# A change to a kernel

A Trainium2 kernel in raw Bass. Each change is traced through the code before it is run; then its result is given, and at the end why.

## The inputs

From the reference program:

~~~python
kernel_name = 'mk_audio_tower_d1_tok_audfeat256_r4_bad35e'
~~~

The reference program's inputs, by name, type and shape:

~~~text
x: float32 [64, 4, 256]
L0_tok_W1: float32 [64, 4]
L0_tok_b1: float32 [64]
L0_tok_W2: float32 [64, 64]
L0_tok_b2: float32 [64]
L0_tok_W3: float32 [64, 4]
L0_tok_b3: float32 [64]
L0_tok_W4: float32 [64, 64]
L0_tok_b4: float32 [64]
L0_attn_Wq: float32 [64, 64]
L0_attn_bq: float32 [64]
L0_attn_Wk: float32 [64, 64]
L0_attn_bk: float32 [64]
L0_attn_Wv: float32 [64, 64]
L0_attn_bv: float32 [64]
L0_attn_Wg: float32 [64, 192]
L0_attn_bg: float32 [192]
L0_attn_input_bias: float32 [64]
L0_attn_norm_scale: float32 [64]
L0_ffn_Wr: float32 [64, 8]
L0_ffn_br: float32 [8]
L0_ffn_W1: float32 [8, 64, 64]
L0_ffn_b1: float32 [8, 64]
L0_ffn_g1: float32 [8, 64]
L0_ffn_be1: float32 [8, 64]
L0_ffn_m1: float32 [8, 64]
L0_ffn_v1: float32 [8, 64]
L0_ffn_W2: float32 [8, 64, 64]
L0_ffn_b2: float32 [8, 64]
L0_ffn_g2: float32 [8, 64]
L0_ffn_be2: float32 [8, 64]
L0_ffn_m2: float32 [8, 64]
L0_ffn_v2: float32 [8, 64]
L0_ffn_Wo: float32 [8, 64, 64]
L0_ffn_bo: float32 [8, 64]
~~~

## The kernel

This version passes the check below. Parts that the changes do not touch are left out, as marked.

~~~python
from contextlib import ExitStack
import concourse.bass as bass
from concourse import mybir
F32 = mybir.dt.float32
ALU = mybir.AluOpType
ACT = mybir.ActivationFunctionType
AX_X = mybir.AxisListType.X
P = 128
D = 64
T = 256
NB = 64
GB = 8
SB = GB // 2
G = NB // GB
PC = SB * T
HC = PC // 2
C = 128
REF = 0.45
# ... lines 19 to 34 stand in the diff
def build(nc, x, tok_W1, tok_b1, tok_W2, tok_b2, tok_W3, tok_b3, tok_W4, tok_b4, Wq, bq, Wk, bk, Wv, bv,
          Wg, bg, input_bias, norm_scale, Wr, br, W1, b1, g1, be1, m1, v1, W2, b2, g2, be2, m2, v2, Wo, bo, out):
    with ExitStack() as ctx:
        def sb(name, shape):
            return ctx.enter_context(nc.sbuf_tensor(name, shape, F32))
        def sem(name):
            return ctx.enter_context(nc.semaphore(name))
        ident = sb("ident", [P, P])
        mean_mat = sb("mean_mat", [P, P])
        center_mat = sb("center_mat", [P, P])
# ... lines 45 to 51 stand in the diff
        fw1 = sb("fw1", [P, EP, P])
# ... lines 53 to 60 left out
        col2 = sb("col2", [P, 8])
# ... lines 62 to 65 left out
        HH = sb("HH", [P, NB // 2 * T])
# ... lines 67 to 78 stand in the diff
        LF_UT = sb("LF_UT", [P, PC])
        LI = sb("LI", [P, PC])
        NN = sb("NN", [P, PC])
        K = sb("K", [P, PC])
        H2_4 = sb("H2_4", [P, PC])
# ... lines 84 to 90 stand in the diff
        ends = sb("ends", [P, GB])
        lam = sb("lam", [P, GB])
        SQL = sb("SQL", [P, PC])
        RSL = sb("RSL", [P, PC])
        zeros = sb("zeros", [P, C])
        wide_f = sb("wide_f", [P, 2])
# ... lines 97 to 111 stand in the diff
        wb = NN[:, :].rearrange("p (t c) -> p t c", t=2)
# ... lines 113 to 119 left out
        TBALL = ctx.enter_context(nc.psum_tensor("TB", [P, 2048], F32))
# ... lines 121 to 130 stand in the diff
        def hs(h):
            return slice(HC * h, HC * h + HC)
        def tc(j):
            return slice(512 * j, 512 * j + 512)
        def rowsof(ap, c=T):
            return ap.rearrange("p (n c) -> p n c", c=c)
        def hh(a, h):
            return HH[:, bass.ds(a * PC + HC * h, HC)]
        def xn2(a, h):
            return XN2[:, bass.ds(a * PC + HC * h, HC)]
        def col(name):
            i = ROWS.index(name)
            return cols[:, i:i + 1]
# ... lines 144 to 155 stand in the diff
        mask_ready = sem("mask_ready")
        mats = sem("mats")
        setup_mm = sem("setup_mm")
        setup_out = sem("setup_out")
        derived = sem("derived")
# ... lines 161 to 166 left out
        rows_out = sem("rows_out")
# ... lines 168 to 174 stand in the diff
            "o_abs", "o_exp", "o_log", "sp_out", "ee_out", "et_out",
# ... lines 176 to 184 left out
        def after(engine, semaphore, count):
            if not isinstance(count, int) or count > 0:
                engine.wait_ge(semaphore, count)
        range_min, range_mm, range_all, wide_ready = (sem(n) for n in ("range_min", "range_mm", "range_all", "wide_ready"))
        feat_cleared, hr_cleared = sem("feat_cleared"), sem("hr_cleared")
# ... lines 190 to 192 left out
        def settle(engine, it, mix, att, late):
# ... lines 194 to 200 stand in the diff
            engine.wait_ge(wide_ready, 1)
            wide = engine.value_load(wide_i[:, :], min_val=0, max_val=1)
            with engine.If(wide != 0):
# ... lines 204 to 210 left out
                if again:
# ... lines 212 to 236 stand in the diff
                    sp.dma_start(wproj[half[h], i, :], w).then_inc(att_loaded, 16)
# ... lines 238 to 240 left out
            for dst, vs in ((v_rows, (v1, v2)), (g_rows, (g1, g2))):
                for i, v in enumerate(vs):
# ... lines 243 to 257 stand in the diff
                    sp.wait_ge(b["tr_out"], 2 * g + f + 1)
# ... lines 259 to 262 left out
            for f in range(2):
                sp.wait_ge(stored[f], 64 * G)
# ... lines 265 to 277 stand in the diff
            nc.gpsimd.memset(ones_row[:, :], 1.0).then_inc(cleared, 1)
# ... lines 279 to 300 left out
            def turn(it, att, late, plain=False):
# ... lines 302 to 310 left out
                if att:
                    pool.wait_ge(s["m_out"], SB * a + SB)
# ... lines 313 to 321 stand in the diff
                    nc.gpsimd.tensor_tensor(LI[:, :], LI[:, :], NC_[:, :], ALU.add).then_inc(s["ar_out"], 1)
# ... lines 323 to 349 left out
            def clear_feat():
# ... lines 351 to 358 stand in the diff
                after(pool, b["res"], 2 * F - 3)
# ... lines 360 to 362 left out
        def _(act):
            act.wait_ge(w_cleared, 1)
            for h in range(2):
                act.dma_start(w2_raw[half[h], D * h:D * h + D], tok_W2).then_inc(mix_loaded, 16)
# ... lines 367 to 395 stand in the diff
                        act.wait_ge(ahead["l1_mm"], 2 * (done + i) + k + 1)
# ... lines 397 to 404 left out
            def turn(it, mix, att, late, plain=False):
# ... lines 406 to 408 left out
                last_late = it == G + 1 and not plain
# ... lines 410 to 424 stand in the diff
                        nc.scalar.activation(SQL[:, hs(h)], HR[:, hs(h)], ACT.Square).then_inc(s["sqo_out"], 1)
# ... lines 426 to 432 stand in the diff
                        nc.scalar.activation(RS_FS[:, hs(h)], QB[h][:, :], ACT.Ln, bias=TOK_EPS)\
                            .then_inc(s["rs_ln"], 1)
                    for h in range(2):
                        act.wait_ge(s["rs_ln"], 2 * a + h + 1)
                        nc.scalar.activation(RS_FS[:, hs(h)], RS_FS[:, hs(h)], ACT.Exp, scale=-0.5)\
# ... lines 438 to 456 stand in the diff
                        nc.scalar.activation(LI[:, hs(h)], QB[h][:, :], ACT.Tanh, bias=bias_i, scale=0.1)\
# ... lines 458 to 472 left out
                if late:
                    for h in range(2):
                        act.wait_ge(s["rr_ln"], 2 * l + h + 1)
# ... lines 476 to 482 stand in the diff
                        nc.scalar.activation(V[:, hs(h)], QB[2 + h][:, :], ACT.Identity, bias=col("bv"))\
# ... lines 484 to 488 left out
# ... lines 489 to 502 stand in the diff
                        nc.scalar.activation(SQL[:, hs(h)], QB[2 + h][:, :], ACT.Square).then_inc(s["sq2_out"], 1)
# ... lines 504 to 511 left out
                if att:
# ... lines 513 to 518 left out
                    nc.scalar.activation(SQ[:, :], SQ[:, :], ACT.Ln, bias=1.0).then_inc(s["o_log"], 1)
# ... lines 520 to 526 stand in the diff
                        nc.scalar.activation(RSL[:, hs(h)], QB[2 + h][:, :], ACT.Ln, bias=TOK_EPS)\
# ... lines 528 to 532 left out
                if last:
# ... lines 534 to 546 stand in the diff
                        nc.scalar.activation(NN[:, hs(h)], QB[2 + h][:, :], ACT.Square).then_inc(s["den_sq"], 1)
# ... lines 548 to 553 left out
                if att:
# ... lines 555 to 567 stand in the diff
# ... lines 568 to 593 left out
        def _(pe):
            pe.wait_ge(id_ready, 2)
            for _ in range(N_WARM):
                pe.matmul(QB[0][:, 0:P], ident[:, :], ident[:, :], start=True, stop=True)
# ... lines 598 to 617 stand in the diff
# ... lines 618 to 648 left out
            def values(a, n):
# ... lines 650 to 653 left out
                for c, w in ((0, T), (1, C)):
                    for k in range(2):
                        mm = pe.matmul(QB[n][half[k], T * c:T * c + w],
# ... lines 657 to 668 stand in the diff
# ... lines 669 to 689 left out
            def turn(it, mix, att, late, plain=False):
                a, l = it - 1, it - 2
                gm, ga, gl = (it - G, a - G, l - G) if plain else (it, a, l)
                last = it == G and not plain
# ... lines 694 to 715 stand in the diff
                        pe.wait_ge(s["sq_out"], 2 * a + h + 1)
                        pe.matmul(QB[h][:, :], mean_mat[:, :], SQ[:, hs(h)], start=True, stop=True)\
# ... lines 718 to 725 stand in the diff
                        pe.matmul(QB[2 + h][:, :], mean_mat[:, :], SQL[:, hs(h)], start=True, stop=True)\
                            .then_inc(s["rms_mm"], 1)
# ... lines 728 to 746 stand in the diff
                    scores(a, (0, 1))
                    scores(a, (2, 3))
# ... lines 749 to 755 stand in the diff
                            pe.wait_ge(s["at_out"], GB * a + 3 + h)
# ... lines 757 to 762 left out
# ... lines 763 to 769 stand in the diff
# ... lines 770 to 774 left out
# ... lines 775 to 781 stand in the diff
                        pe.wait_ge(s["at_out"], GB * a + 6 + h + 1)
# ... lines 783 to 795 left out
                if att and plain:
                    for h in range(2):
                        with pe.Fori(0, D) as j:
# ... lines 799 to 801 left out
# ... lines 802 to 818 stand in the diff
# ... lines 819 to 824 left out
# ... lines 825 to 831 stand in the diff
# ... lines 832 to 887 left out
        def _(dve):
            for m, v in ((mean_mat, 1.0 / D), (sum_mat, 1.0)):
                for h in range(2):
                    nc.vector.memset(m[half[h], D * h:D * h + D], v).then_inc(mats, 1)
                    nc.vector.memset(m[half[h], D * (1 - h):D * (1 - h) + D], 0.0).then_inc(mats, 1)
# ... lines 893 to 921 stand in the diff
                    nc.vector.tensor_tensor(AT[:, SB * (bb % 2) + bb // 2, :], QB[SCORE_BANK[bb]][:, 0:3 * C], causal[:, :], ALU.mult)\
                        .then_inc(s["at_out"], 1)
            def turn(it, mix, att, late, plain=False):
                a, l = it - 1, it - 2
                gm, ga, gl = (it - G, a - G, l - G) if plain else (it, a, l)
# ... lines 927 to 942 stand in the diff
# ... lines 943 to 945 left out
                if late:
                    dve.wait_ge(s["xn2_out"], 2 * l)
                    for h in range(2):
                        dve.wait_ge(s["den_out"], l + 1)
                        dve.wait_ge(s["rms_mm"], 2 * l + h + 1)
# ... lines 951 to 957 stand in the diff
# ... lines 958 to 961 left out
                        nc.vector.tensor_scalar(K[:, hs(h)], QB[2 + h][:, :], col("bk"), 1.0 / 8.0, ALU.add,
                                                ALU.mult).then_inc(s["k_out"], 1)
                    for h in range(2):
                        dve.wait_ge(s["proj_mm"], 12 * a + 6 + h + 1)
                        nc.vector.tensor_scalar(Q[:, hs(h)], QB[h][:, :], col("bq"), None, ALU.add)\
# ... lines 967 to 970 left out
                    nc.vector.scalar_tensor_tensor(out=LF_UT[:, :], in0=LF_UT[:, :], scalar=0.0, in1=SQ[:, :],
                                                   op0=ALU.min, op1=ALU.subtract).then_inc(s["lf_out"], 1)
# ... lines 973 to 982 stand in the diff
                        nc.vector.scalar_tensor_tensor(out=hh(gl, h), in0=RSL[:, hs(h)], scalar=out_scale,
# ... lines 984 to 990 stand in the diff
# ... lines 991 to 1007 left out
                if att and plain:
# ... lines 1009 to 1015 stand in the diff
                        nc.vector.tensor_copy(xn2(gl, h), QB[2 + h][:, :]).then_inc(s["xc2_out"], 1)
# ... lines 1017 to 1023 stand in the diff
                                                   op0=ALU.max, op1=ALU.add).then_inc(s["sp_out"], 1)
# ... lines 1025 to 1031 left out
                            .then_inc(s["nn_out"], 1)
# ... lines 1033 to 1039 stand in the diff
                        dve.wait_ge(s["rs2_out"], 2 * l + h + 1)
# ... lines 1041 to 1068 left out
                if att and not plain:
                    if late:
                        dve.wait_ge(s["y_out"], 2 * l + 2)
                    for n in range(SB):
                        dve.wait_ge(s["tmp_out"], SB * a + n + 1)
                        nc.vector.scalar_tensor_tensor(out=HR3[:, n, C:T], in0=SQ[:, C * n:C * n + C],
                                                       scalar=lam[:, 2 * n + 1:2 * n + 2], in1=QB[n][:, T:T + C],
# ... lines 1076 to 1085 stand in the diff
                        if not plain:
                            dve.wait_ge(s["hr_out"], SB * a + 2 * h + 2)
                            dve.wait_ge(s["hr_a"], SB * a + 2 * h + 2)
# ... lines 1089 to 1106 stand in the diff
                nc.vector.tensor_tensor(bn_t[:, i, :], bn_cols(bn), bn_cols(mn), ALU.subtract).then_inc(bn_ready, 1)
# ... lines 1108 to 1225 left out
~~~

## The check

Each version is built for the chip and then run in the instruction-level simulator with its race detector on. The run must end, and the outputs must be finite and agree with the reference within bounds. A version can fail by a data race, a semaphore race, a deadlock, NaN or inf, wrong values, a read of memory that it has not written, or a refusal by the build. The simulator fills memory that was never written with NaN and refuses most reads of bytes that still belong to an earlier tile. The race detector takes semaphore waits and drains, with what follows from them, as order. Queue order serves between TensorE's matmuls and transposes, except in the row-tile case below; on another engine it does not order a compute instruction's write after an earlier compute instruction's read, whatever the distance. It also counts as data races, when nothing orders them, two engines on one PSUM bank and 32-partition quadrant, reads included; two matmuls from different row tiles of one tiling mode into one bank and quadrant; and two Pool instructions in which different Q7 cores both read or both write the same 16 partitions, the cores being counted from each operand's start partition. A wait on an engine's compute instruction covers its earlier compute instructions. Most reads of SBUF or PSUM bytes last written under another tensor's name are refused, padding included.

## Change 1, to the kernel above

~~~diff
--- before.py
+++ after.py
@@ -19,16 +19,16 @@
 E = 8
 LN_EXP, LN, EXP_TANH = "natural_log_exp_and_others", "natural_log", "exp_and_others"
 EP = E // 2
-UW = T + 1
+UW = T + 2
+MW = T + 1
+KA, KC = 6, 7
 FC = 512
 NFC = NB // 2 * T // FC
 TOK_EPS, RMS_EPS, BN_EPS = 1e-5, 1e-8, 1e-3
-ROWS = ["tok_b1", "tok_b2", "tok_b3", "tok_b4", "bq", "bk", "bv", "bgi", "bgf", "bgo", "input_bias", "norm_scale"]
+ROWS = ["bq", "bk", "bv", "bgi", "bgf", "bgo", "input_bias", "norm_scale"]
 BN_ROWS = ["b1", "g1", "be1", "m1", "v1", "b2", "g2", "be2", "m2", "v2"]
-NM, NV, NBN = 4, len(ROWS), len(BN_ROWS) * EP
+NV, NBN = len(ROWS), len(BN_ROWS) * EP
 SCORE_BANK = (0, 1, 2, 3, 0, 1, 0, 1)
-JS = (2, 3, 0, 1)
-JS_LAST = (2, 0, 3, 1)
 WIDEST = -140.0
 N_WARM = 14
 RMS_SCALE = 2.0 ** 40
@@ -45,7 +45,7 @@
         sum_mat = sb("sum_mat", [P, P])
         causal = sb("causal", [P, 3 * C])
         cols = sb("cols", [P, NV + NBN])
-        wac = sb("wac", [4, P])
+        w_in = sb("w_in", [P, 3 * D])
         w2T = sb("w2T", [P, P])
         w4T = sb("w4T", [P, D])
         wproj = sb("wproj", [P, 6, D])
@@ -67,12 +67,11 @@
         XN2 = sb("XN2", [P, NB // 2 * T])
         feat = sb("feat", [P, T])
         decay_ends = sb("decay_ends", [P, G * GB])
-        X = sb("X", [4, GB * T])
-        A = sb("A", [P, GB * T])
-        CT = sb("CT", [P, PC])
-        Z = sb("Z", [P, GB * T])
+        X = sb("X", [P, 2, 512])
         U = sb("U", [P, GB * UW])
-        UF = sb("UF", [P, GB * UW])
+        E1 = sb("E1", [P, 2048])
+        E2 = sb("E2", [P, 2048])
+        E3 = sb("E3", [P, 1024])
         SQ = sb("SQ", [P, PC])
         XC_IS = sb("XC_IS", [P, PC])
         RS_FS = sb("RS_FS", [P, PC])
@@ -84,7 +83,7 @@
         Q = sb("Q", [P, PC])
         V = sb("V", [P, PC])
         EO = sb("EO", [P, PC])
-        M = sb("M", [P, SB * UW])
+        M = sb("M", [P, SB * MW])
         NC_ = sb("NC_", [P, PC])
         HR = sb("HR", [P, PC])
         AT = sb("AT", [P, GB, 3 * C])
@@ -97,15 +96,16 @@
         wide_i = ctx.enter_context(nc.sbuf_tensor("wide_i", [1, 1], mybir.dt.int32))
         sel = RSL[:, HC:HC + P]
         vk, m_row, mq = SQL[:, 0:HC], SQL[:, HC:PC], RSL[:, 0:HC]
-        mix_rows = SQL[0:NM, 0:P]
-        att_rows = SQL[0:NV - NM, 2 * P:3 * P]
+        att_rows = SQL[0:NV, 2 * P:3 * P]
         bn_rows = SQL[0:NBN, P:2 * P]
         w2_raw = RSL[:, 0:P]
         w4_raw = RSL[0:D, P:2 * P]
+        in_raw = SQL[0:D, 3 * P:3 * P + 2 * KC].rearrange("o (t r) -> o t r", r=KC)
+        in_rep = SQL[0:D, 4 * P:6 * P].rearrange("o (t i r) -> o t i r", t=2, r=32)
         g_rows, v_rows = XN2[:, 6 * PC:7 * PC], XN2[:, 7 * PC:8 * PC]
-        H1 = [A[:, 0:1024].rearrange("p (s c) -> p s c", s=2), A[:, 1024:2048].rearrange("p (s c) -> p s c", s=2)]
-        H2 = [Z[:, 0:1024].rearrange("p (s c) -> p s c", s=2), Z[:, 1024:2048].rearrange("p (s c) -> p s c", s=2)]
-        H2_AHEAD = [CT[:, :], Z[:, 1024:2048], U[:, 0:1024], K[:, :], H2_4[:, :], RS_FS[:, :], Z[:, 0:1024]]
+        H1 = [E1[:, 0:1024].rearrange("p (s c) -> p s c", s=2), E1[:, 1024:2048].rearrange("p (s c) -> p s c", s=2)]
+        H2 = [E2[:, 0:1024].rearrange("p (s c) -> p s c", s=2), E2[:, 1024:2048].rearrange("p (s c) -> p s c", s=2)]
+        H2_AHEAD = [E3[:, :], E2[:, 1024:2048], U[:, 0:1024], K[:, :], H2_4[:, :], RS_FS[:, :], E2[:, 0:1024]]
         H2_AHEAD = [v.rearrange("p (s c) -> p s c", s=2) for v in H2_AHEAD]
         WM = [AT[:, 0:4, 0:T], AT[:, 4:8, 0:T]]
         BOW = LF_UT[:, 0:T]
@@ -121,10 +121,7 @@
         TB = [TBALL[:, 512 * j:512 * j + 512] for j in range(4)]
         QB = [ctx.enter_context(nc.psum_tensor(f"QB{j}", [P, 512], F32)) for j in range(4)]
         U3 = U[:, :].rearrange("p (n c) -> p n c", c=UW)
-        UF3 = UF[:, :].rearrange("p (n c) -> p n c", c=UW)
-        A3 = A[:, :].rearrange("p (n c) -> p n c", c=T)
-        Z3 = Z[:, :].rearrange("p (n c) -> p n c", c=T)
-        M3 = M[:, :].rearrange("p (n c) -> p n c", c=UW)
+        M3 = M[:, :].rearrange("p (n c) -> p n c", c=MW)
         NC3 = NC_[:, :].rearrange("p (n c) -> p n c", c=C)
         HR3 = HR[:, :].rearrange("p (n c) -> p n c", c=T)
         half = [slice(0, D), slice(D, P)]
@@ -144,12 +141,16 @@
         def bn_cols(name):
             i = NV + BN_ROWS.index(name) * EP
             return cols[:, i:i + EP]
-        neg_bf, bias_i, neg_bo, a_bias, c_bias, out_scale = (col2[:, i:i + 1] for i in range(6))
+        neg_bf, bias_i, neg_bo, out_scale = (col2[:, i:i + 1] for i in range(4))
         mix_loaded = sem("mix_loaded")
         bn_loaded = sem("bn_loaded")
         att_loaded = sem("att_loaded")
         ffn_loaded = sem("ffn_loaded")
-        x_in = sem("x_in")
+        x_in = [sem("x_in0"), sem("x_in1")]
+        x_again = sem("x_again")
+        x_ones = sem("x_ones")
+        in_cleared = sem("in_cleared")
+        in_copied = sem("in_copied")
         w_cleared = sem("w_cleared")
         cleared = sem("cleared")
         id_ready = sem("id_ready")
@@ -168,7 +169,7 @@
         t2_ready = sem("t2_ready")
         folded = sem("folded")
         s = {n: sem(n) for n in (
-            "ac_mm", "a_out", "c_out", "u0_out", "mix_relu", "mix_mm", "mix_add", "uf_out", "fin_mm", "fin_add", "h1_out",
+            "mix_mm", "relu_a", "relu_v", "fin_first", "fin_mm", "h1_a", "h1_v",
             "lnc_mm", "sq_out", "xc_out", "var_mm", "rs_ln", "rs_out", "xn_out",
             "proj_mm", "f_out", "i_out", "k_out", "q_out", "v_out", "o_out",
             "f_abs", "f_exp", "f_log", "lf_out", "li_out", "m_out", "t1_out", "lf2_out", "lg_out",
@@ -194,7 +195,8 @@
             if mix:
                 engine.wait_ge(s["feat_out"], SB * it)
             if att:
-                engine.wait_ge(s["h1_out"], 2 * it)
+                engine.wait_ge(s["h1_a"], it)
+                engine.wait_ge(s["h1_v"], it)
             if late:
                 engine.wait_ge(s["o_h"], 2 * it - 2)
         def plain_pass(engine, turn, prepare=None, again=None):
@@ -212,25 +214,27 @@
                     for i in range(N_AHEAD + 1):
                         again(i, N_AHEAD)
         N_AHEAD = 2 * EP - 1
-        N_MIX, N_ATT, N_FFN, N_BN = NM + 5, 18, 13, len(BN_ROWS)
+        N_MIX, N_ATT, N_FFN, N_BN = 10, 18, 13, len(BN_ROWS)
         def load_rows(engine, name, v):
             i, n = ROWS.index(name), 3 if v is bg else 1
-            dst, loaded = (mix_rows[i:i + n, :], mix_loaded) if i < NM else (att_rows[i - NM:i - NM + n, :], att_loaded)
-            engine.dma_start(dst.rearrange("a (t d) -> a t d", t=2),
+            engine.dma_start(att_rows[i:i + n, :].rearrange("a (t d) -> a t d", t=2),
                              v.rearrange("(a t d) -> a t d", a=n, t=1).to_broadcast([n, 2, D]))\
-                .then_inc(loaded, 16)
+                .then_inc(att_loaded, 16)
         block = ctx.enter_context(nc.Block())
         @block.sync
         def _(sp):
-            def load_x(g):
-                return sp.dma_start(X[:, :].rearrange("d (b l) -> d b l", l=T),
-                                    x[bass.ds(g * GB, GB)].rearrange("b d l -> d b l"))
-            with nc.allow_non_contiguous_dma(reason="weights of 64 x 4"):
-                sp.dma_start(wac[:, 0:D], tok_W1.rearrange("o d -> d o")).then_inc(mix_loaded, 16)
-                sp.dma_start(wac[:, D:P], tok_W3.rearrange("o d -> d o")).then_inc(mix_loaded, 16)
-            for n, v in (("tok_b1", tok_b1), ("tok_b2", tok_b2), ("tok_b3", tok_b3), ("tok_b4", tok_b4)):
-                load_rows(sp, n, v)
-            load_x(0).then_inc(x_in, 16)
+            def load_x(g, buf, loaded):
+                for j in range(4):
+                    sp.dma_start(X[32 * j:32 * j + 4, buf, :].rearrange("d (b l) -> d b l", l=T),
+                                 x[bass.ds(g * GB + 2 * j, 2)].rearrange("b d l -> d b l")).then_inc(loaded, 16)
+            with nc.allow_non_contiguous_dma(reason="biases as columns"):
+                sp.dma_start(in_raw[:, 0, 0:4], tok_W1).then_inc(mix_loaded, 16)
+                sp.dma_start(in_raw[:, 1, 0:4], tok_W3).then_inc(mix_loaded, 16)
+                for t, r, v in ((0, 4, tok_b1), (0, 5, tok_b2), (1, 4, tok_b3), (1, 5, tok_b4), (1, 6, tok_b4)):
+                    sp.dma_start(in_raw[:, t, r:r + 1], v.rearrange("(o a) -> o a", a=1)).then_inc(mix_loaded, 16)
+            sp.wait_ge(x_ones, 1)
+            load_x(0, 0, x_in[0])
+            load_x(1, 1, x_in[1])
             sp.wait_ge(mix_loaded, 16 * N_MIX)
             for i, w in enumerate((Wg[:, D:2 * D], Wg[:, 0:D], Wk, Wq, Wv, Wg[:, 2 * D:3 * D])):
                 for h in range(2):
@@ -243,15 +247,15 @@
                     sp.dma_start(dst[:, 512 * i:512 * i + 512],
                                  v.rearrange("(a e) h -> a (e h)", a=1).to_broadcast([P, E * D]))\
                         .then_inc(rows_loaded, 16)
-            with sp.Fori(1, G) as g:
-                sp.wait_ge(s["ac_mm"], 4 * g)
-                load_x(g).then_inc(x_in, 16)
+            for g in range(2, G):
+                sp.wait_ge(s["fin_mm"], 2 * g - 2)
+                load_x(g, g % 2, x_in[g % 2])
             sp.wait_ge(wide_ready, 1)
             wide = sp.value_load(wide_i[:, :], min_val=0, max_val=1)
             with sp.If(wide != 0):
                 with sp.Fori(0, G) as g:
-                    sp.wait_ge(s["ac_mm"], 4 * (g + G))
-                    load_x(g).then_inc(x_in, 16)
+                    sp.wait_ge(s["fin_mm"], 2 * (g + G))
+                    load_x(g, 0, x_again)
             ov = out.rearrange("(g s f n) (b i) (e j) -> g s e f i n b j", g=G, s=2, f=2, n=2, i=32, e=2)
             with sp.Fori(0, G) as g:
                 for f in range(2):
@@ -265,13 +269,15 @@
         @block.gpsimd
         def _(pool):
             nc.gpsimd.memset(w2_raw[:, :], 0.0).then_inc(w_cleared, 1)
+            nc.gpsimd.memset(X[:, :, :], 1.0).then_inc(x_ones, 1)
+            nc.gpsimd.memset(in_rep, 0.0).then_inc(in_cleared, 1)
             nc.gpsimd.memset(ident[:, :], 0.0).then_inc(id_ready, 1)
             pool.wait_ge(id_ready, 1)
             nc.gpsimd.affine_select(out=ident[:, :], in_=ident[:, :], compare_op=ALU.not_equal, fill=1.0, base=0,
                                     pattern=[[-1, P]], channel_multiplier=1).then_inc(id_ready, 1)
             nc.gpsimd.memset(fw2[:, :, :], 0.0).then_inc(w_cleared, 1)
-            nc.gpsimd.memset(U3[:, :, 0:1], 0.0).then_inc(cleared, 1)
-            nc.gpsimd.memset(UF[:, :], 0.0).then_inc(cleared, 1)
+            for c in (0, UW - 1):
+                nc.gpsimd.memset(U3[:, :, c:c + 1], 0.0).then_inc(cleared, 1)
             nc.gpsimd.memset(M3[:, :, 0:1], 0.0).then_inc(cleared, 1)
             nc.gpsimd.memset(feat[:, :], 0.0).then_inc(cleared, 1)
             nc.gpsimd.memset(zeros[:, :], 0.0).then_inc(cleared, 1)
@@ -313,9 +319,9 @@
                     nc.gpsimd.tensor_tensor(rowsof(LF_UT[:, :]), rowsof(LF_UT[:, :]), M3[:, :, 0:T], ALU.add)\
                         .then_inc(s["t1_out"], 1)
                     pool.wait_ge(s["t1_out"], a + 1)
-                    nc.gpsimd.tensor_tensor(rowsof(LF_UT[:, :]), rowsof(LF_UT[:, :]), M3[:, :, 1:UW], ALU.subtract)\
+                    nc.gpsimd.tensor_tensor(rowsof(LF_UT[:, :]), rowsof(LF_UT[:, :]), M3[:, :, 1:MW], ALU.subtract)\
                         .then_inc(s["lf2_out"], 1)
-                    nc.gpsimd.tensor_tensor(rowsof(LI[:, :]), rowsof(LI[:, :]), M3[:, :, 1:UW], ALU.subtract)\
+                    nc.gpsimd.tensor_tensor(rowsof(LI[:, :]), rowsof(LI[:, :]), M3[:, :, 1:MW], ALU.subtract)\
                         .then_inc(s["lg_out"], 1)
                     pool.wait_ge(s["is_out"], a + 1)
                     pool.wait_ge(s["nd_out"], a + 1)
@@ -351,8 +357,9 @@
                 pool.wait_ge(s["feat_out"], SB * G)
                 pool.wait_ge(ahead["h2"], 2 * N_AHEAD)
                 nc.gpsimd.memset(feat[:, :], 0.0).then_inc(feat_cleared, 1)
-                nc.gpsimd.memset(U3[:, :, 0:1], 0.0).then_inc(feat_cleared, 1)
-                pool.wait_ge(feat_cleared, 2)
+                for c in (0, UW - 1):
+                    nc.gpsimd.memset(U3[:, :, c:c + 1], 0.0).then_inc(feat_cleared, 1)
+                pool.wait_ge(feat_cleared, 3)
             plain_pass(pool, plain_turn, clear_feat)
             pool.wait_ge(b["bo_out"], 1)
             for F in range(2 * G):
@@ -367,29 +374,12 @@
             act.dma_start(w4_raw.rearrange("o (t d) -> o t d", t=2),
                           tok_W4.rearrange("o (t d) -> o t d", t=1).to_broadcast([D, 2, D])).then_inc(mix_loaded, 16)
             nc.scalar.preload_act_table_set(LN_EXP)
-            act.wait_ge(derived, 2)
-            def inputs(it, js):
-                for i in js:
-                    j = JS[i]
-                    act.wait_ge(s["ac_mm"], 4 * it + i + 1)
-                    nc.scalar.activation(A3[half[0], 2 * j:2 * j + 2, :], rowsof(TB[j][half[0], :]), ACT.Identity,
-                                         bias=a_bias[half[0], :]).then_inc(s["a_out"], 1)
-                    nc.scalar.activation(A3[half[1], 2 * j:2 * j + 2, ::-1], rowsof(TB[j][half[0], :]), ACT.Identity,
-                                         bias=a_bias[half[0], :]).then_inc(s["a_out"], 1)
-            def relu(it, k, js):
-                for i in js:
-                    j = JS[i]
-                    act.wait_ge(s["mix_add"], 28 * it + 4 * k + i + 1)
-                    nc.scalar.activation(U3[:, 2 * j:2 * j + 2, 1:UW], Z3[:, 2 * j:2 * j + 2, :], ACT.Relu)\
-                        .then_inc(s["mix_relu"], 1)
-            def last_relu(it, js):
-                for i in js:
-                    j = JS_LAST[i]
-                    act.wait_ge(s["mix_add"], 28 * it + 24 + i + 1)
-                    nc.scalar.activation(UF3[half[0], 2 * j:2 * j + 2, 1:T], Z3[half[0], 2 * j:2 * j + 2, 0:T - 1],
-                                         ACT.Relu).then_inc(s["uf_out"], 1)
-                    nc.scalar.activation(UF3[half[1], 2 * j:2 * j + 2, 0:T - 1],
-                                         Z3[half[1], 2 * j:2 * j + 2, T - 2::-1], ACT.Relu).then_inc(s["uf_out"], 1)
+            act.wait_ge(cleared, 6)
+            def relu(it, k):
+                for j in (0, 2):
+                    act.wait_ge(s["mix_mm"], 32 * it + 4 * k + j + 1)
+                    nc.scalar.activation(U3[:, 2 * j:2 * j + 2, 1:T + 1], rowsof(TB[j][:, :]), ACT.Relu)\
+                        .then_inc(s["relu_a"], 1)
             def ahead_step(i, done=0):
                 if i < N_AHEAD:
                     for k in range(2):
@@ -410,15 +400,14 @@
                 if plain:
                     settle(act, it, mix, att, late)
                 if mix:
-                    inputs(it, (0, 1))
+                    after(act, s["fin_mm"], 2 * it)
+                    relu(it, 0)
                 if att:
                     for h in range(2):
                         act.wait_ge(s["lnc_mm"], 2 * a + h + 1)
                         nc.scalar.activation(SQ[:, hs(h)], QB[h][:, :], ACT.Square).then_inc(s["sq_out"], 1)
                 if last:
                     ahead_step(0)
-                if mix:
-                    inputs(it, (2, 3))
                 if late:
                     for h in range(2):
                         act.wait_ge(s["o_h"], 2 * l + h + 1)
@@ -426,7 +415,7 @@
                 if last_late:
                     ahead_step(5)
                 if mix:
-                    relu(it, 0, (0, 1))
+                    relu(it, 1)
                 if att:
                     for h in range(2):
                         act.wait_ge(s["var_mm"], 2 * a + h + 1)
@@ -438,19 +427,15 @@
                             .then_inc(s["rs_out"], 1)
                 if last:
                     ahead_step(1)
-                if mix:
-                    relu(it, 0, (2, 3))
                 if att:
                     nc.scalar.preload_act_table_set(EXP_TANH)
                 if mix:
-                    relu(it, 1, (0, 1))
+                    relu(it, 2)
                 if att:
                     for h in range(2):
                         act.wait_ge(s["proj_mm"], 12 * a + h + 1)
                         nc.scalar.activation(LF_UT[:, hs(h)], QB[2 + h][:, :], ACT.Identity, bias=neg_bf, scale=-1.0)\
                             .then_inc(s["f_out"], 1)
-                if mix:
-                    relu(it, 1, (2, 3))
                 if att:
                     for h in range(2):
                         act.wait_ge(s["proj_mm"], 12 * a + 2 + h + 1)
@@ -476,7 +461,7 @@
                         nc.scalar.activation(RSL[:, hs(h)], RSL[:, hs(h)], ACT.Exp, scale=-0.5)\
                             .then_inc(s["rr_out"], 1)
                 if mix:
-                    relu(it, 2, range(4))
+                    relu(it, 3)
                 if att:
                     for h in range(2):
                         act.wait_ge(s["proj_mm"], 12 * a + 8 + h + 1)
@@ -489,14 +474,14 @@
                 if last:
                     ahead_step(2)
                 if mix:
-                    relu(it, 3, range(4))
+                    relu(it, 4)
                 if att:
                     act.wait_ge(s["lf2_out"], a + 1)
                     nc.scalar.activation(RS_FS[:, :], LF_UT[:, :], ACT.Exp).then_inc(s["fs_out"], 1)
                     act.wait_ge(s["lg_out"], a + 1)
                     nc.scalar.activation(XC_IS[:, :], LI[:, :], ACT.Exp).then_inc(s["is_out"], 1)
                 if mix:
-                    relu(it, 4, range(4))
+                    relu(it, 5)
                 if late:
                     for h in range(2):
                         act.wait_ge(s["l2c_mm"], 2 * l + h + 1)
@@ -520,7 +505,7 @@
                 if last:
                     ahead_step(3)
                 if mix:
-                    relu(it, 5, range(4))
+                    relu(it, 6)
                 if late:
                     for h in range(2):
                         act.wait_ge(s["var2_mm"], 2 * l + h + 1)
@@ -534,13 +519,11 @@
                     act.wait_ge(s["ik_out"], G)
                     ahead_step(4)
                 if mix:
-                    last_relu(it, (0, 1))
+                    relu(it, 7)
                 if att and not plain:
                     for h in range(2):
                         act.wait_ge(s["ut_mm"], 2 * a + h + 1)
                         nc.scalar.activation(LF_UT[:, hs(h)], QB[h][:, :], ACT.Identity).then_inc(s["ut_out"], 1)
-                if mix:
-                    last_relu(it, (2, 3))
                 if att:
                     for h in range(2):
                         act.wait_ge(s["den_mm"], 2 * a + h + 1)
@@ -555,13 +538,12 @@
                     act.wait_ge(s["ee_out"], a + 1)
                     nc.scalar.activation(EO[:, :], EO[:, :], ACT.Exp, scale=-1.0).then_inc(s["et_out"], 1)
                 if mix:
-                    for h in range(2):
-                        act.wait_ge(s["fin_add"], 2 * it + h + 1)
-                        nc.scalar.activation(hh(gm, h), Z[:, hs(h)], ACT.Relu, bias=c_bias).then_inc(s["h1_out"], 1)
+                    act.wait_ge(s["fin_mm"], 2 * it + 1)
+                    nc.scalar.activation(hh(gm, 0), TB[0][:, :], ACT.Relu).then_inc(s["h1_a"], 1)
             turn(0, True, False, False)
-            act.wait_ge(derived, 6)
+            act.wait_ge(derived, 4)
             turn(1, True, True, False)
-            act.wait_ge(setup_out, 5)
+            act.wait_ge(setup_out, 7)
             for i, n in enumerate(("v1", "v2")):
                 nc.scalar.activation(bn_s[:, i, :], bn_cols(n), ACT.Ln, bias=BN_EPS).then_inc(bn_ln, 1)
             act.wait_ge(bn_ln, 2)
@@ -598,20 +580,31 @@
             pe.wait_ge(mix_loaded, 16 * N_MIX)
             pe.transpose(TB[0][:, 0:P], w2_raw, ident[:, :]).then_inc(setup_mm, 1)
             pe.transpose(TB[1][:, 0:D], w4_raw, ident[0:D, 0:D]).then_inc(setup_mm, 1)
-            pe.transpose(TB[2][:, 0:NM], mix_rows, ident[0:NM, 0:NM]).then_inc(setup_mm, 1)
-            pe.wait_ge(setup_out, 3)
+            pe.wait_ge(in_copied, 2)
+            for t in range(2):
+                pe.transpose(TB[2][:, D * t:D * t + D], in_rep[:, t].rearrange("o i r -> o (i r)"),
+                             ident[0:D, 0:D]).then_inc(setup_mm, 1)
+            pe.wait_ge(setup_out, 5)
             pe.wait_ge(cleared, 6)
-            def inputs(it, js):
-                for j in js:
-                    pe.matmul(TB[j][:, :], wac[:, :], X[:, tc(j)], start=True, stop=True).then_inc(s["ac_mm"], 1)
-            def layer(it, k, js):
-                for j in js:
+            def inputs(it, k, buf):
+                for j in range(4):
+                    if k > 0:
+                        pe.wait_ge(s["relu_v" if j % 2 else "relu_a"], 16 * it + 2 * (k - 1) + j // 2 + 1)
+                    elif j < 2:
+                        after(pe, s["h1_v" if j else "h1_a"], it)
+                    mm = pe.matmul(TB[j][:, :], w_in[32 * j:32 * j + KA, 0:P], X[32 * j:32 * j + KA, buf, :],
+                                   start=True, stop=(k == 0))
                     if k == 0:
-                        pe.wait_ge(s["u0_out"], 4 * it + JS.index(j) + 1)
-                    else:
-                        pe.wait_ge(s["mix_relu"], 24 * it + 4 * (k - 1) + JS.index(j) + 1)
-                    pe.matmul(TB[j][:, :], w2T[:, :], U3[:, 2 * j:2 * j + 2, 0:T], start=True, stop=True)\
-                        .then_inc(s["mix_mm"], 1)
+                        mm.then_inc(s["mix_mm"], 1)
+            def layer(it, k, buf):
+                inputs(it, k, buf)
+                for j0 in (0, 2):
+                    for j in (j0, j0 + 1):
+                        for r in range(2):
+                            down = r ^ (j % 2 * (k - 1) % 2)
+                            mm = pe.matmul(TB[j][half[r ^ (j % 2)], :], w2T[half[r], D * r:D * r + D],
+                                           U3[half[r], 2 * j:2 * j + 2, 2 * down:2 * down + T], start=False, stop=True)
+                        mm.then_inc(s["mix_mm"], 1)
             def project(a, l, p, late):
                 freed = (None, "rs_ln", "f_out", "i_out", "k_out", "q_out")[p]
                 for h in range(2):
@@ -657,12 +650,25 @@
                                        LF_UT[:, C * (2 * n + c) + D * k:C * (2 * n + c) + D * k + D],
                                        AT[:, SB * k + n, T * c:T * c + w], start=True, stop=True)
                 mm.then_inc(s["av_mm"], 1)
-            def final(it, h):
-                pe.wait_ge(s["uf_out"], 8 * it + 4 * h + 4)
-                for k in range(2):
-                    n = SB * k + 2 * h
-                    mm = pe.matmul(TB[h][half[k], :], w4T[:, :], UF3[:, n:n + 2, 0:T], start=True, stop=True)
-                mm.then_inc(s["fin_mm"], 1)
+            def final(it, buf):
+                def half_sum(a, start):
+                    for j in (0, 2, 3, 1):
+                        down = a ^ (j // 2)
+                        r = down ^ (j % 2)
+                        if start:
+                            pe.wait_ge(s["relu_v" if j % 2 else "relu_a"], 16 * it + 14 + j // 2 + 1)
+                        mm = pe.matmul(TB[j % 2][half[j // 2], :], w4T[half[r], :],
+                                       U3[half[r], 2 * j:2 * j + 2, 2 * down:2 * down + T], start=start, stop=not start)
+                        if start:
+                            mm.then_inc(s["fin_first"], 1)
+                        elif j in (2, 1):
+                            mm.then_inc(s["fin_mm"], 1)
+                half_sum(0, True)
+                for j in range(4):
+                    pe.matmul(TB[j % 2][half[j // 2], :], w_in[32 * j:32 * j + KC, P:P + D], X[32 * j:32 * j + KC, buf, :],
+                              start=False, stop=False)
+                pe.wait_ge(s["fin_first"], 4 * it + 4)
+                half_sum(1, False)
             def experts_in(t, banks, done):
                 F = t // EP
                 for i in range(2):
@@ -694,22 +700,23 @@
                 last_late = it == G + 1 and not plain
                 if plain:
                     settle(pe, it, mix, att, late)
-                if mix:
-                    pe.wait_ge(x_in, 16 * it + 16)
-                    after(pe, s["mix_add"], 28 * it)
-                    inputs(it, JS[0:2])
+                buf = 0 if plain else it % 2
+                if mix:
+                    if plain:
+                        pe.wait_ge(x_again, 64 * gm + 64)
+                    else:
+                        pe.wait_ge(x_in[buf], 64 * (it // 2) + 64)
+                    inputs(it, 0, buf)
                 if att:
                     for h in range(2):
                         if not plain:
                             after(pe, s["hr_out"], SB * a - SB + h + 1)
-                        pe.wait_ge(s["h1_out"], 2 * a + h + 1)
+                        pe.wait_ge(s["h1_v" if h else "h1_a"], a + 1)
                         center(QB[h], h, hh(ga, h), s["lnc_mm"])
                 if last:
                     ahead_step(0)
                 if mix:
-                    after(pe, s["fin_add"], 2 * it)
-                    inputs(it, JS[2:4])
-                    layer(it, 0, JS[0:2])
+                    layer(it, 1, buf)
                 if att:
                     for h in range(2):
                         pe.wait_ge(s["xc_out"], 2 * a + h + 1)
@@ -718,8 +725,6 @@
                             .then_inc(s["var_mm"], 1)
                 if last_late:
                     ahead_step(5)
-                if mix:
-                    layer(it, 0, JS[2:4])
                 if late:
                     for h in range(2):
                         pe.wait_ge(s["sqo_out"], 2 * l + h + 1)
@@ -728,19 +733,19 @@
                 if last:
                     ahead_step(1)
                 if mix:
-                    layer(it, 1, JS)
+                    layer(it, 2, buf)
                 if att:
                     for p in range(4):
                         project(a, l, p, late)
                 if mix:
-                    layer(it, 2, JS)
+                    layer(it, 3, buf)
                 if att:
                     for p in range(4, 6):
                         project(a, l, p, late)
                 if last:
                     ahead_step(2)
                 if mix:
-                    layer(it, 3, JS)
+                    layer(it, 4, buf)
                 if att and not plain:
                     pe.wait_ge(s["k_out"], 2 * a + 2)
                     pe.wait_ge(s["q_out"], 2 * a + 2)
@@ -749,7 +754,7 @@
                 if last_late:
                     ahead_step(6)
                 if mix:
-                    layer(it, 4, JS)
+                    layer(it, 5, buf)
                 if late:
                     for h in range(2):
                         if att:
@@ -763,7 +768,7 @@
                 if last:
                     ahead_step(3)
                 if mix:
-                    layer(it, 5, JS)
+                    layer(it, 6, buf)
                 if att and not plain:
                     scores(a, (6, 7))
                 if late:
@@ -775,7 +780,7 @@
                 if last:
                     ahead_step(4)
                 if mix:
-                    layer(it, 6, JS_LAST)
+                    layer(it, 7, buf)
                 if att and not plain:
                     for h in range(2):
                         pe.wait_ge(s["u_out"], 2 * a + h + 1)
@@ -802,17 +807,17 @@
                             pe.wait_ge(rec, J * REC + 2)
                             pe.matmul(QB[0][:, :], sel, K[:, hs(h)], start=True, stop=True)
                             pe.matmul(QB[1][:, :], sel, Q[:, hs(h)], start=True, stop=True).then_inc(bcast_mm, 1)
-                for n in range(SB):
-                    if att and not plain:
+                if mix:
+                    final(it, buf)
+                if att and not plain:
+                    for n in range(SB):
                         values(a, n)
-                    if mix and n % 2 == 1:
-                        final(it, n // 2)
             turn(0, True, False, False)
             pe.wait_ge(att_loaded, 16 * N_ATT)
-            pe.transpose(QB[2][:, 0:NV - NM], att_rows, ident[0:NV - NM, 0:NV - NM]).then_inc(setup_mm, 1)
+            pe.transpose(QB[2][:, 0:NV], att_rows, ident[0:NV, 0:NV]).then_inc(setup_mm, 1)
             pe.wait_ge(bn_loaded, 16 * N_BN)
             pe.transpose(QB[3][:, 0:NBN], bn_rows, ident[0:NBN, 0:NBN]).then_inc(setup_mm, 1)
-            pe.wait_ge(setup_out, 5)
+            pe.wait_ge(setup_out, 7)
             pe.wait_ge(mats, 9)
             turn(1, True, True, False)
             turn(2, True, True, True)
@@ -825,7 +830,7 @@
             pe.transpose(QB[0][0:1, 0:P], wide_f[:, 0:1], ident[:, :]).then_inc(range_mm, 1)
             ahead_step(7)
             def wait_cleared():
-                pe.wait_ge(feat_cleared, 2)
+                pe.wait_ge(feat_cleared, 3)
             plain_pass(pe, turn, wait_cleared, ahead_step)
             pe.wait_ge(s["feat_out"], SB * G)
             pe.wait_ge(bn_ready, 8)
@@ -893,29 +898,23 @@
             dve.wait_ge(mats, 8)
             dve.wait_ge(id_ready, 2)
             nc.vector.tensor_tensor(center_mat[:, :], ident[:, :], mean_mat[:, :], ALU.subtract).then_inc(mats, 1)
-            for i, (dst, src) in enumerate(((w2T[:, :], TB[0][:, 0:P]), (w4T[:, :], TB[1][:, 0:D]),
-                                            (cols[:, 0:NM], TB[2][:, 0:NM]))):
-                dve.wait_ge(setup_mm, i + 1)
+            dve.wait_ge(mix_loaded, 16 * N_MIX)
+            dve.wait_ge(in_cleared, 1)
+            for t, n in enumerate((KA, KC)):
+                nc.vector.tensor_copy(in_rep[:, t, :, 0:n], in_raw[:, t:t + 1, 0:n].to_broadcast([D, 4, n]))\
+                    .then_inc(in_copied, 1)
+            for i, (dst, src, n) in enumerate(((w2T[:, :], TB[0][:, 0:P], 1), (w4T[:, :], TB[1][:, 0:D], 2),
+                                               (w_in[:, 0:D], TB[2][:, 0:D], 4), (w_in[:, D:P], TB[2][:, 0:D], 4),
+                                               (w_in[:, P:P + D], TB[2][:, D:P], 4))):
+                dve.wait_ge(setup_mm, n)
                 nc.vector.tensor_copy(dst, src).then_inc(setup_out, 1)
-            dve.wait_ge(setup_out, 3)
-            nc.vector.tensor_tensor(a_bias, col("tok_b1"), col("tok_b2"), ALU.add).then_inc(derived, 1)
-            nc.vector.scalar_tensor_tensor(out=c_bias, in0=col("tok_b4"), scalar=2.0, in1=col("tok_b3"),
-                                           op0=ALU.mult, op1=ALU.add).then_inc(derived, 1)
             dve.wait_ge(cleared, 6)
             dve.wait_ge(mask_ready, 3)
-            def add(it, k, js):
-                for i, j in enumerate(js):
-                    dve.wait_ge(s["mix_mm"], 28 * it + 4 * k + i + 1)
-                    nc.vector.tensor_tensor(Z[:, tc(j)], TB[j][:, :], A[:, tc(j)], ALU.add).then_inc(s["mix_add"], 1)
-            def start(it, js):
-                for i in js:
-                    j = JS[i]
-                    dve.wait_ge(s["ac_mm"], 4 * it + i + 1)
-                    nc.vector.tensor_copy(CT[half[j // 2], 512 * (j % 2):512 * (j % 2) + 512], TB[j][half[1], :])\
-                        .then_inc(s["c_out"], 1)
-                    dve.wait_ge(s["a_out"], 8 * it + 2 * i + 2)
-                    nc.vector.tensor_scalar(U3[:, 2 * j:2 * j + 2, 1:UW], A3[:, 2 * j:2 * j + 2, :], 0.0, None,
-                                            ALU.max).then_inc(s["u0_out"], 1)
+            def relu(it, k):
+                for j in (1, 3):
+                    dve.wait_ge(s["mix_mm"], 32 * it + 4 * k + j + 1)
+                    nc.vector.tensor_scalar(U3[:, 2 * j:2 * j + 2, 1:T + 1], rowsof(TB[j][:, :]), 0.0, None, ALU.max)\
+                        .then_inc(s["relu_v"], 1)
             def scores(a, bs):
                 for bb in bs:
                     dve.wait_ge(s["at_mm"], GB * a + bb + 1)
@@ -927,16 +926,15 @@
                 if plain:
                     settle(dve, it, mix, att, late)
                 if mix:
-                    dve.wait_ge(s["fin_add"], 2 * it)
-                    start(it, (0, 1))
+                    after(dve, s["fin_mm"], 2 * it)
+                    relu(it, 0)
                 if att:
                     dve.wait_ge(s["nn_out"], SB * a)
                     for h in range(2):
                         dve.wait_ge(s["sq_out"], 2 * a + h + 1)
                         nc.vector.tensor_copy(XC_IS[:, hs(h)], QB[h][:, :]).then_inc(s["xc_out"], 1)
                 if mix:
-                    start(it, (2, 3))
-                    add(it, 0, JS)
+                    relu(it, 1)
                 if att:
                     for h in range(2):
                         dve.wait_ge(s["xc_out"], 2 * a + h + 1)
@@ -951,7 +949,7 @@
                         nc.vector.tensor_tensor(RSL[:, hs(h)], QB[2 + h][:, :], NN[:, hs(h)], ALU.add)\
                             .then_inc(s["rms_add"], 1)
                 if mix:
-                    add(it, 1, JS)
+                    relu(it, 2)
                 if att:
                     if late:
                         dve.wait_ge(s["ik_out"], a)
@@ -973,10 +971,10 @@
                     dve.wait_ge(s["lf_out"], a + 1)
                     dve.wait_ge(s["li_out"], a + 1)
                     for n in range(SB):
-                        nc.vector.tensor_tensor_scan(M3[:, n, 1:UW], LF_UT[:, T * n:T * n + T], LI[:, T * n:T * n + T],
+                        nc.vector.tensor_tensor_scan(M3[:, n, 1:MW], LF_UT[:, T * n:T * n + T], LI[:, T * n:T * n + T],
                                                      0.0, ALU.add, ALU.max).then_inc(s["m_out"], 1)
                 if mix:
-                    add(it, 2, JS)
+                    relu(it, 3)
                 if late:
                     for h in range(2):
                         dve.wait_ge(s["y_out"], 2 * l + h + 1)
@@ -984,7 +982,7 @@
                                                        in1=hh(gl, h), op0=ALU.mult, op1=ALU.add)\
                             .then_inc(s["h2_out"], 1)
                 if mix:
-                    add(it, 3, JS)
+                    relu(it, 4)
                 if att and not plain:
                     scores(a, range(0, 4))
                     dve.wait_ge(s["lf2_out"], a + 1)
@@ -1009,7 +1007,7 @@
                     nc.vector.memset(NC_[:, :], 0.0).then_inc(s["nd_out"], 1)
                     nc.vector.memset(HR[:, :], 0.0).then_inc(hr_cleared, 1)
                 if mix:
-                    add(it, 4, JS)
+                    relu(it, 5)
                 if late:
                     for h in range(2):
                         dve.wait_ge(s["sq2_out"], 2 * l + h + 1)
@@ -1017,7 +1015,7 @@
                 if att and not plain:
                     scores(a, range(4, 6))
                 if mix:
-                    add(it, 5, JS)
+                    relu(it, 6)
                 if att:
                     dve.wait_ge(s["o_log"], a + 1)
                     nc.vector.scalar_tensor_tensor(out=EO[:, :], in0=EO[:, :], scalar=0.0, in1=SQ[:, :],
@@ -1033,7 +1031,7 @@
                 if att and not plain:
                     scores(a, range(6, 8))
                 if mix:
-                    add(it, 6, JS_LAST)
+                    relu(it, 7)
                 if late:
                     for h in range(2):
                         dve.wait_ge(s["xc2_out"], 2 * l + h + 1)
@@ -1076,10 +1074,8 @@
                                                        op0=ALU.mult, op1=ALU.add).then_inc(s["hr_a"], 1)
                         nc.vector.tensor_copy(HR3[:, n, 0:C], QB[n][:, 0:C]).then_inc(s["hr_out"], 1)
                 if mix:
-                    for h in range(2):
-                        dve.wait_ge(s["fin_mm"], 2 * it + h + 1)
-                        nc.vector.tensor_tensor(Z[:, hs(h)], TB[h][:, :], CT[:, hs(h)], ALU.add)\
-                            .then_inc(s["fin_add"], 1)
+                    dve.wait_ge(s["fin_mm"], 2 * it + 2)
+                    nc.vector.tensor_scalar(hh(gm, 1), TB[1][:, :], 0.0, None, ALU.max).then_inc(s["h1_v"], 1)
                 if att:
                     dve.wait_ge(s["et_out"], a + 1)
                     for h in range(2):
@@ -1089,18 +1085,18 @@
                         nc.vector.tensor_tensor(HR[:, hs(h)], HR[:, hs(h)], EO[:, hs(h)], ALU.mult)\
                             .then_inc(s["o_h"], 1)
             turn(0, True, False, False)
-            dve.wait_ge(setup_mm, 4)
-            nc.vector.tensor_copy(cols[:, NM:NV], QB[2][:, 0:NV - NM]).then_inc(setup_out, 1)
             dve.wait_ge(setup_mm, 5)
+            nc.vector.tensor_copy(cols[:, 0:NV], QB[2][:, 0:NV]).then_inc(setup_out, 1)
+            dve.wait_ge(setup_mm, 6)
             nc.vector.tensor_copy(cols[:, NV:NV + NBN], QB[3][:, 0:NBN]).then_inc(setup_out, 1)
-            dve.wait_ge(setup_out, 4)
+            dve.wait_ge(setup_out, 6)
             nc.vector.tensor_scalar(neg_bf, col("bgf"), -1.0, None, ALU.mult).then_inc(derived, 1)
             nc.vector.tensor_scalar(bias_i, col("bgi"), col("input_bias"), 0.1, ALU.add, ALU.mult).then_inc(derived, 1)
             nc.vector.tensor_scalar(neg_bo, col("bgo"), -1.0, None, ALU.mult).then_inc(derived, 1)
             nc.vector.tensor_scalar(out_scale, col("norm_scale"), RMS_SCALE ** 0.5, None, ALU.mult)\
                 .then_inc(derived, 1)
             turn(1, True, True, False)
-            dve.wait_ge(setup_out, 5)
+            dve.wait_ge(setup_out, 7)
             dve.wait_ge(bn_rs, 1)
             for i, (gn, bn, mn) in enumerate((("g1", "b1", "m1"), ("g2", "b2", "m2"))):
                 nc.vector.tensor_tensor(bn_s[:, i, :], bn_s[:, i, :], bn_cols(gn), ALU.mult).then_inc(bn_ready, 1)
~~~

### Trace

1. Hunks in order.
- Constants: UW becomes 258, MW 257, KA/KC 6/7. The four token biases leave ROWS, so NV is 8. JS and JS_LAST go.
- Buffers: `w_in` replaces `wac`. X becomes [128,2,512]. A, CT, Z and UF go, and E1, E2, E3 come. M uses MW.
- Views: `mix_rows` goes, and `in_raw` and `in_rep` appear in SQL. The col2 views drop to four.
- Semaphores: x_in becomes a pair, and x_again, x_ones, in_cleared, in_copied, relu_a, relu_v, fin_first, h1_a and h1_v are new.
- SP: new weight loads, and x in four row groups with two buffers.
- Pool: sets X to 1, clears in_rep and clears both U edges.
- ACT: ReLU of TB[0] and TB[2], and hh half 0.
- PE: inputs, layer and final rewritten with accumulation in TB.
- DVE: setup copies, ReLU of TB[1] and TB[3], and hh half 1.

2. Setup loads. SP issues W1, W3 and five bias columns (7). ACT issues two W2 and one W4 (3). Total 10 = `N_MIX`. ATT needs 12 wproj plus bq, bk, bv, bg, input_bias and norm_scale: 18, which matches. The load_rows calls for these six are not printed.

3. SQL overlap. att_rows uses columns 256-383, bn_rows 128-255, in_raw 384-397 and in_rep 512-767. All are disjoint. Is `in_raw[:, 0, 6]`, never written, read? DVE copies `0:n` with n=6 for t=0, so no. For t=1 all of 0..6 is written. The rest of in_rep is zero, behind `dve.wait_ge(in_cleared, 1)`.

4. Broadcast and transposes. in_rep[:, t] flattens to 128 columns, so output partition 32i+r holds input r in each of four groups. TB[2] columns 0:64 hold W1 rows and 64:128 hold W3 rows. `w_in` gets W1 twice and then W3. The bias sum is b1+b2 for the first and b3+2*b4 for the second, as in the old a_bias and c_bias. Setup_mm reaches 4, and the waits 1, 2, 4, 4, 4 are met. setup_out reaches 5 before inputs, then 6 and 7. The later setup_mm values are 5 and 6, as waited. derived now ends at 4, as ACT waits.

5. X. `sp.wait_ge(x_ones, 1)` orders the fill before the loads. Rows 4..6 of each group stay 1. Each load adds 64. it=0 waits x_in[0]≥64, it=2 waits ≥128 and it=7 waits x_in[1]≥256. Four loads went to each buffer, so the counts fit. Can g=2 overwrite buffer 0 early? SP waits fin_mm≥2, which is it=0's last matmul; its completion covers the earlier w_in reads. For g=7 it waits 12, the end of it=5. In the plain pass, g=0 waits 16 and g=1 waits 18, and PE waits 64*gm+64 on x_again. No wait can be met by a later group's increments, since those loads start only after fin_mm.

6. U edges. The cleared count is two U edges, M, feat, zeros and ones_row: 6. The data sit in columns 1..256, with zeros in 0 and 257. Offset 0 gives t-1 and offset 2 gives t+1; the last column read is 257, within 258. H2_AHEAD[2] spoils U[0:1024], and the plain pass clears both edges again; `feat_cleared` reaches 3 and PE waits 3.

7. Direction bookkeeping. For even j, down=r and the output half is r. For odd j at k=1, r=0 has down=0 and goes to half 1. At k=2, r=1 has down=1^1=0 and goes to half 0. At k=7, (k-1)%2=0, so down=0 comes from r=0 and lands in half 1. In final with j=1, a=0, down=0 and r=1: the forward data. With a=1, down=1 and r=0: the backward data. With j=3, a=0, down=1 and r=0: the backward data. Seven recurrent layers were run before (0..6), and seven are now (1..7). The old final put rows 0,1 in TB0 lower, 4,5 in TB0 upper, 2,3 in TB1 lower and 6,7 in TB1 upper; `TB[j % 2][half[j // 2]]` does the same.

8. Accumulation bits. inputs starts with 128 output columns, clearing all four quadrants of bank j and overwriting it. The two layer matmuls then add in disjoint halves. In final, each start touches its own 64 partitions, and the PSUM page puts clearing at bank × written quadrants, so j=2's start leaves j=0's lower half alone. Input and second-sum matmuls add. Each element gets three terms, as wanted.

9. Row tiles into one bank and quadrant. In layer, bank j half h is always fed by r=h^(j%2), unchanged over k. In final the first sum keeps that: TB1 half 0 gets r=1, as layer 7 did. The second sum turns it round: TB0 half 0 gets r=1 after r=0. `pe.wait_ge(s["fin_first"], 4 * it + 4)` closes this same-mode pair; four increments per group fit. Do w_in matmuls clash? final's j=2 uses row tile 64 in TB0 upper, where layer 7's input used row tile 0. relu_a, waited before final's starts, follows layer 7's mix_mm, so that pair is ordered. Against the K=64 matmuls the 32-row ones are another tiling mode, where the check accepts queue order. At the next group, inputs for j=0 and 1 wait h1_a and h1_v, which follow fin_mm.

10. PSUM reads against PE writes. ACT at (it,k,j) waits 32it+4k+j+1; each group adds 4+28=32. PE rewrites TB[j] at k after relu count 16it+2(k-1)+j//2+1; for k=1, j=3 that is 2, after both DVE ReLUs of k=0. final's j=0 waits relu_a 15 and j=2 waits 16. j=3 waits relu_v 16, covering TB1's reader. ACT reads TB0 at fin_mm 2it+1, raised by j=2 when both halves are complete. PE may still be writing TB1, another bank. DVE waits 2it+2. TB2 and TB3 at the next k=0 were released by the relu waits in final.

11. U reuse. ReLU k follows mix_mm of that j, raised on the second r, so both reads are over. ReLU 0 of the next group waits `fin_mm, 2 * it` on both engines. Does ahead use U too early, now that final reads it? In turn G those writes follow PE results issued after final, and PE also waits h1 there. The ahead internals are left out.

12. Removed waits and deadlock. The fin_add, u0_out and mix_add waits all guarded Z, A or CT, which are gone. PE runs inputs 0, center, layer 1, var, layer 2, projections, layer 3; ACT and DVE place relu 0, 1, 2, 3 correspondingly. final comes before values and needs only relu 7, which both engines issue before their values-dependent work. DVE's fin_mm wait sits after hr_out, and PE needs nothing from it in between. No cycle appears.

13. Legality and space. K=6 at partitions 0/32/64/96 with 128 output columns is row tiling. K=7 with 64 columns into 0/64 is also placed at legal starts. VectorE takes one PSUM tensor input and writes SBUF fp32. SBUF shrinks by about 12 KiB. Semaphores: +5 named, and the dictionary list goes from 11 to 7, so about one more; the total cannot be formed. `x_in[buf]` needs a Python integer in normal turns; the steady turns' loop is left out.

14. No fault was found on the printed lines. The riskiest new access is the second final sum into a quadrant just written by the other row tile, closed by the fin_first wait. The forecast is a pass, with the residual risk in the mixed 32/64-row modes and the unseen turn loop.

Verdict before the run: it passes the check (chance of passing: 77 in 100).

### Result

The version failed with a data race.

~~~text
RaceCondition: Single-core race (core 0)
WRITE(SQ) without proper synchronization with prior op READ(SQ) which is DVE instruction #575, but this WRITE is only synchronized with DVE instructions through #574.
Prior Instruction I-9872 : DVE TensorScalarPtr wait:S[tmp_out]>=26 out=[dt.float32@HR_set+384:[[1024, 128], [1, 128]]] in=[dt.float32@SQ_set+128:[[1024, 128], [1, 128]], dt.float32@lam_set+3:[[8, 128], [1, 1]], dt.float32@QB1_set+256:[[512, 128], [1, 128]]] op0=AluOpType.mult reverse0=False op1=AluOpType.add reverse1=False apply_transpose=False is_tensor_scalar_addr=False is_scalar_tensor_tensor=True is_tensor_tensor_scan=False negate_second_output=False  update:S[hr_a]++1
Current Instruction I-1904 : ACT Activation wait:S[lnc_mm]>=15 out=[dt.float32@SQ_set:[[1024, 128], [1, 512]]] in=[dt.float32@QB0_set:[[512, 128], [1, 512]], 0, 1, 0] func=ActivationFunctionType.Square  update:S[sq_out]++1
~~~

## Trying a fix

The write is ACT's `Square` of half 0, a = 7, into SQ columns 0 to 511. The prior read is DVE's `hr_a` instruction at 26 = 4*6 + 1 + 1, so a = 6, n = 1; n = 2 and 3 read the same half. The order reaches only #574, the `hr_out` copy of n = 0, through PE's wait for 4*7 - 4 + 1 = 25 and then `lnc_mm`. Formerly PE waited for `h1_out`, which followed `fin_add`, issued on DVE after that loop. The change made half 0 depend on `h1_a`, which needs only `fin_mm`. In turns with a mix part, `inputs` still waits for `h1_v`; turn G has none. The repair must order this write after all four reads, and ordering the first `lnc_mm` after them does so. PE's existing `hr_out` wait already carries order to ACT and is skipped in plain turns, whose counts do not advance.

~~~diff
--- before.py
+++ after.py
@@ -711,5 +711,5 @@
                     for h in range(2):
                         if not plain:
-                            after(pe, s["hr_out"], SB * a - SB + h + 1)
+                            after(pe, s["hr_out"], SB * a)
                         pe.wait_ge(s["h1_v" if h else "h1_a"], a + 1)
                         center(QB[h], h, hh(ga, h), s["lnc_mm"])
~~~

At a = 7 PE now waits for 28, the copy of n = 3, which follows every `hr_a` read of a = 6 on DVE, and `lnc_mm` passes that order to ACT. At a = 0 the wait vanishes. The values behind those copies are issued by PE in the preceding turn, so no cycle arises, and no count or space changes. The second half already waits for `h1_v`. What remains is a later fault in the tail, the plain turns or the left-out lines. Chance of passing: 83 in 100.

The patched version passed the check.

The run confirms that the added order closes the race and that no other fault shows under this check; the patched version was not run on a chip. The patch cures the fault. In turn 8 it gives up the overlap of half 0's `center` with the HR copies of n=1 to 3, though QB[0] itself needs only n=0's. Making half 0 wait for `h1_v` also would do. That this turn has no mix part rests on a left-out call.

## Why change 1 failed

The deciding rule is the check's: order between engines comes from semaphore waits and drains, with what follows from them, and of DVE's own instructions a wait on one covers only that one and those before it. Before the change, ACT waited for `fin_add` before raising `h1_out`, so PE's wait covered the reads. The Trainium skill's big-picture page also calls unsynchronised access to the same memory a real hazard, so a chip could give wrong data, depending on timing; not run.

The trace in hindsight. Step 12 went wrong: "The fin_add, u0_out and mix_add waits all guarded Z, A or CT, which are gone." PE's waits for `mix_add` and `fin_add` before `inputs` also guarded DVE's reads of the TB banks, which the relu and h1 waits now cover. Beyond that, `fin_add` carried DVE's finished HR loop onward. The printed lines showed this: `in0=SQ[:, C * n:C * n + C]` stands in the DVE loop before the removed `fin_add`, and the new half 0 goes straight from `fin_mm` to `h1_a`.

Setting `SB * a - SB + h + 1` = 25 against the 28 reads completed by a=6, in the turn without `mix`, would have exposed n=1 to 3. Step 9 used `h1_a` only as following `fin_mm`, step 10 checked only the TB0 read of the instruction that raises it, and no step followed SQ.

To carry over. When a result path stops passing through an engine, list the earlier reads and writes on that engine which its removed semaphore also ordered. Trace the next conflicting access to each such buffer, including in the last pipeline turn, where other stages no longer supply waits.
